# A change to a kernel

A Trainium2 kernel in Tile for eight cores. Each change is traced through the code before it is run; then its result is given, and at the end why.

## The inputs

From the reference program:

~~~python
kernel_name = 'mk_perceiver_d1_seqx_r2_2c8477'
~~~

The reference program's inputs, by name, type and shape, before any split over the cores:

~~~text
x: bfloat16 [1, 512, 512]
ctx_1024: bfloat16 [1, 8192, 512]
L0_xattn_w_sim: bfloat16 [1536]
L0_xattn_b_sim: bfloat16 [1]
L0_xattn_W_qv: bfloat16 [2048, 512]
L0_xattn_b_qv: bfloat16 [512]
L0_attn_Wq: bfloat16 [512, 1024]
L0_attn_bq: bfloat16 [1024]
L0_attn_Wk: bfloat16 [512, 256]
L0_attn_bk: bfloat16 [256]
L0_attn_Wv: bfloat16 [512, 256]
L0_attn_bv: bfloat16 [256]
L0_attn_Wo: bfloat16 [1024, 512]
L0_attn_bo: bfloat16 [512]
L0_ffn_gate_w: bfloat16 [512, 8]
L0_ffn_sh_gate: bfloat16 [512, 1024]
L0_ffn_sh_up: bfloat16 [512, 1024]
L0_ffn_sh_down: bfloat16 [1024, 512]
L0_ffn_rt_gate: bfloat16 [8, 512, 1024]
L0_ffn_rt_up: bfloat16 [8, 512, 1024]
L0_ffn_rt_down: bfloat16 [8, 1024, 512]
~~~

## The kernel

This version passes the check below.

~~~python
import numpy as np
import concourse.bass as bass
from concourse import mybir
from contextlib import ExitStack
AX = ("core_a", "core_b", "hbm")
GROUPS = [list(range(8))]
BF = mybir.dt.bfloat16
F32 = mybir.dt.float32
I32 = mybir.dt.int32
ACTF = mybir.ActivationFunctionType
ALU = mybir.AluOpType
AXX = mybir.AxisListType.X
CAP = 128
WARM0 = 10
def input_shard_spec():
    return {
        "ctx_1024": (None, AX, None),
        "L0_ffn_rt_gate": (AX, None, None),
        "L0_ffn_rt_up": (AX, None, None),
        "L0_ffn_rt_down": (AX, None, None),
    }
def _consts():
    p = np.arange(128)
    ident = np.eye(128, dtype=np.float32)
    e16 = (p[:, None] % 16 == np.arange(16)[None, :]).astype(np.float32)
    ustrict = (p[:, None] < p[None, :]).astype(np.float32)
    iota = np.broadcast_to(p[None, :].astype(np.float32), (128, 128)).copy()
    expand = np.zeros((128, 128), np.float32)
    for q in range(16):
        expand[q, q::16] = 1.0
    rot = np.zeros((128, 128), np.float32)
    for m in range(128):
        if m % 64 < 32:
            rot[m + 32, m] = -1.0
        else:
            rot[m - 32, m] = 1.0
    d = 64
    inv = (1.0 / (np.float32(10000.0) ** (np.arange(0, d, 2, dtype=np.float32) / np.float32(d)))).astype(np.float32)
    rope = np.zeros((8, 128, 2, 2, 64), np.float32)
    mask = np.zeros((8, 128, 128), np.float32)
    for s in range(8):
        pos = np.array([c * 128 + s * 16 + q for c in range(4) for q in range(16)], np.float32)
        ang = (pos[:, None] * inv[None, :]).astype(np.float32)
        cs = np.concatenate([np.cos(ang), np.cos(ang)], -1).T
        sn = np.concatenate([np.sin(ang), np.sin(ang)], -1).T
        for k, sc in ((0, 1.0), (1, 0.125)):
            for h in range(2):
                rope[s, 64 * h : 64 * h + 64, k, 0] = cs * sc
                rope[s, 64 * h : 64 * h + 64, k, 1] = sn * sc
        for q in range(16):
            mask[s, q, :] = np.where(np.arange(128) <= s * 16 + q, 0.0, -1e30)
    return ident, e16, ustrict, iota, expand, rot, rope, mask
def kernel(tc, ins, outs):
    nc = tc.nc
    import ml_dtypes
    b16 = ml_dtypes.bfloat16
    ident_n, e16_n, us_n, iota_n, exp_n, rot_n, rope_n, mask_n = _consts()
    c_id = nc.inline_tensor(ident_n.astype(b16), name="c_id")
    c_bf = nc.inline_tensor(np.concatenate([us_n, iota_n, exp_n, rot_n, e16_n], axis=1).astype(b16), name="c_bf")
    c_f32 = nc.inline_tensor(np.concatenate([ident_n, e16_n], axis=1).astype(np.float32), name="c_f32")
    eid_n = np.broadcast_to(np.arange(8, dtype=np.float32)[:, None, None], (8, 128, 1))
    c_rope = nc.inline_tensor(np.concatenate([rope_n.reshape(8, 128, 256), eid_n], axis=2).copy(), name="c_rope")
    c_mask = nc.inline_tensor(mask_n.astype(b16), name="c_mask")
    pid = nc.sync.partition_id()
    x = ins["x"][0]
    ctx = ins["ctx_1024"][0]
    wsim = ins["L0_xattn_w_sim"]
    mm = nc.tensor.matmul
    V, A, G = nc.vector, nc.scalar, nc.gpsimd
    st = ExitStack()
    ET = mybir.EngineType
    with st, tc.manual_schedule(engines={ET.PE, ET.Activation, ET.DVE, ET.SP}):
        sb = st.enter_context(tc.sbuf_pool(name="sb", bufs=1))
        wk = st.enter_context(tc.sbuf_pool(name="wk", bufs=2))
        es1 = ExitStack()
        p1 = es1.enter_context(tc.sbuf_pool(name="p1", bufs=1))
        ps_s = st.enter_context(tc.psum_pool(name="ps_s", bufs=4))
        ps_t = st.enter_context(tc.psum_pool(name="ps_t", bufs=2))
        ps_o = st.enter_context(tc.psum_pool(name="ps_o", bufs=2))
        def S(name):
            return ps_s.tile([128, 512], F32, name=name, tag="s")
        def T(name, dt=BF):
            return ps_t.tile([128, 1024 if dt == BF else 512], dt, name=name, tag="t")
        def O(name):
            return ps_o.tile([128, 512], F32, name=name, tag="o")
        dma = nc.sync.dma_start
        xt = [p1.tile([128, 512], BF, name=f"xt{c}") for c in range(4)]
        ct = [p1.tile([128, 2, 512], BF, name=f"ct{j}") for j in range(4)]
        cv = ctx.rearrange("(p j) d -> p j d", j=8)
        identt = sb.tile([128, 128], BF, name="identt")
        w12 = sb.tile([12, 128], BF, name="w12")
        dma(out=xt[0][:], in_=x[0:128, :])
        dma(out=xt[1][:], in_=x[128:256, :])
        dma(out=identt[:], in_=c_id[:, :])
        dma(out=xt[2][:], in_=x[256:384, :])
        dma(out=xt[3][:], in_=x[384:512, :])
        dma(out=w12[:], in_=wsim.rearrange("(k p) -> k p", p=128))
        for h in range(4):
            dma(out=ct[h][:], in_=cv[:, 2 * h : 2 * h + 2, :])
        xo = sb.tile([64, 512], BF, name="xo")
        for c in range(4):
            dma(out=xo[16 * c : 16 * c + 16, :], in_=x[bass.ds(pid * 16 + c * 128, 16), :])
        w1b = p1.tile([128, 512], BF, name="w1b")
        dma(out=w1b[:], in_=wsim[0:512].partition_broadcast(128))
        cf = sb.tile([128, 144], F32, name="cf")
        dma(out=cf[:], in_=c_f32[:, :])
        cbf = sb.tile([128, 528], BF, name="cbf")
        dma(out=cbf[:], in_=c_bf[:, :])
        wqv = p1.tile([128, 17, 512], BF, name="wqv")
        wv_v = ins["L0_xattn_W_qv"][:, :].rearrange("(c p) n -> p c n", p=128)
        G.memset(wqv[:, 16, :], 0.0)
        for h in range(4):
            dma(out=wqv[:, 4 * h : 4 * h + 4, :], in_=wv_v[:, 4 * h : 4 * h + 4, :])
        dma(out=wqv[0:1, 16, :], in_=ins["L0_xattn_b_qv"][None, :])
        wkk = sb.tile([128, 5, 256], BF, name="wkk")
        wvv = sb.tile([128, 5, 256], BF, name="wvv")
        wq = sb.tile([128, 5, 1024], BF, name="wq")
        wkr = sb.tile([128, 5, 256], BF, name="wkr")
        wqp = sb.tile([128, 5, 1024], BF, name="wqp")
        for t_, nm, bn in ((wkk, "L0_attn_Wk", "L0_attn_bk"), (wvv, "L0_attn_Wv", "L0_attn_bv")):
            G.memset(t_[:, 4, :], 0.0)
            dma(out=t_[:, 0:4, :], in_=ins[nm][:, :].rearrange("(c p) n -> p c n", p=128))
            dma(out=t_[0:1, 4, :], in_=ins[bn][None, :])
        rope = sb.tile([128, 257], F32, name="rope")
        dma(out=rope[:], in_=c_rope[bass.ds(pid, 1), :, :].rearrange("a p f -> (a p) f"))
        ropv = rope[:, 0:256].rearrange("p (k s t) -> p k s t", k=2, s=2)
        eid = rope[:, 256:257]
        mrow = sb.tile([128, 128], BF, name="mrow")
        dma(out=mrow[:], in_=c_mask[bass.ds(pid, 1), :, :].rearrange("a p f -> (a p) f"))
        gwb = sb.tile([128, 4, 8], BF, name="gwb")
        dma(out=gwb[:], in_=ins["L0_ffn_gate_w"][:, :].rearrange("(c p) n -> p c n", p=128), allow_slow_non_contiguous=True)
        G.memset(wq[:, 4, :], 0.0)
        dma(out=wq[:, 0:4, :], in_=ins["L0_attn_Wq"][:, :].rearrange("(c p) n -> p c n", p=128))
        dma(out=wq[0:1, 4, :], in_=ins["L0_attn_bq"][None, :])
        wo = sb.tile([128, 9, 512], BF, name="wo")
        G.memset(wo[:, 8, :], 0.0)
        shg = sb.tile([128, 4, 1024], BF, name="shg")
        shu = sb.tile([128, 4, 1024], BF, name="shu")
        shd = sb.tile([128, 8, 512], BF, name="shd")
        rtg = sb.tile([128, 4, 1024], BF, name="rtg")
        rtu = sb.tile([128, 4, 1024], BF, name="rtu")
        rtd = sb.tile([128, 8, 512], BF, name="rtd")
        def load_o():
            wo_v = ins["L0_attn_Wo"][:, :].rearrange("(b h g d) n -> h d b g n", b=2, h=2, g=4)
            for hh in range(2):
                for b in range(2):
                    dma(out=wo[64 * hh : 64 * hh + 64, 4 * b : 4 * b + 4, :], in_=wo_v[hh, :, b])
            dma(out=wo[0:1, 8, :], in_=ins["L0_attn_bo"][None, :])
        def load_m(t_, src):
            dma(out=t_[:], in_=src.rearrange("(c p) n -> p c n", p=128))
        ident = identt[:]
        ustr = cbf[:, 0:128]
        iota = cbf[:, 128:256]
        expd = cbf[:, 256:384]
        rotm = cbf[:, 384:512]
        e16 = cbf[:, 512:528]
        identf = cf[:, 0:128]
        e16f = cf[:, 128:144]
        A.preload_act_table_set("natural_log_exp_and_others")
        ones = sb.tile([128, 128], BF, name="ones")
        V.memset(ones[:], 1.0)
        wrm = sb.tile([128, 512], BF, name="wrm")
        V.memset(wrm[:], 0.0)
        def warm(n):
            w_ = S("warm")
            for _ in range(n):
                mm(w_[:, 0:512], lhsT=wrm[:, 0:128], rhs=wrm[:], start=True, stop=True)
        warm(WARM0)
        onesd = sb.tile([128, 128], BF, name="onesd")
        V.memset(onesd[:], 1.0 / 512.0)
        onesf = sb.tile([128, 128], F32, name="onesf")
        V.memset(onesf[:], 1.0)
        epst = sb.tile([128, 1], F32, name="epst")
        V.memset(epst[:], 1e-5)
        wf = sb.tile([128, 3, 4], F32, name="wf")
        w2f, w3f = wf[:, 1, :], wf[:, 2, :]
        gwf = sb.tile([128, 4, 8], F32, name="gwf")
        G.tensor_copy(gwf[:], gwb[:])
        e64 = sb.tile([128, 4, 64], BF, name="e64")
        G.memset(e64[:], 0.0)
        for c in range(4):
            G.tensor_copy(e64[:, c, 16 * c : 16 * c + 16], e16)
        def rstd(out, var, P):
            A.activation(out, var, ACTF.Ln, bias=epst[0:P, :])
            A.activation(out, out, ACTF.Exp, scale=-0.5)
        def ln_stat(src, P, name):
            b6 = wk.tile([P, 6], F32, name=name + "_b6", tag="b6")
            mv = sb.tile([P, 2], F32, name=name + "_mv")
            rs = sb.tile([P, 1], F32, name=name + "_rs")
            V.bn_stats(b6[:], src)
            V.bn_aggr(mv[:], b6[:])
            return mv, rs
        def ln_rs(st_, P=128):
            rstd(st_[1][:], st_[0][:, 1:2], P)
        def ln_norm(dst, src, st_):
            V.tensor_scalar(dst, src, st_[0][:, 0:1], st_[1][:, 0:1], op0=ALU.subtract, op1=ALU.mult)
        hc = [p1.tile([128, 512], BF, name=f"hc{c}") for c in range(4)]
        gT = [p1.tile([128, 4, 256], BF, name=f"gT{h}") for h in range(2)]
        cT = [p1.tile([128, 4, 512], BF, name=f"cT{h}") for h in range(2)]
        def ctx_transpose(j2, pool, engs):
            dst = cT[j2 // 2][:, :, (j2 % 2) * 256 : (j2 % 2) * 256 + 256]
            for q_ in range(2):
                t = pool[0].tile([128, 1024], BF, name="ctp", tag=pool[1])
                for d_ in range(2):
                    for jj in range(2):
                        nc.tensor.transpose(t[:, (d_ * 2 + jj) * 128 : (d_ * 2 + jj + 1) * 128], ct[j2][:, jj, (2 * q_ + d_) * 128 : (2 * q_ + d_) * 128 + 128], ident)
                engs[q_](dst[:, 2 * q_ : 2 * q_ + 2], t[:, 0:512].rearrange("p (d k) -> p d k", d=2))
        def hc_transpose(h):
            for q_ in range(2):
                t = (ps_o if h else ps_s).tile([128, 1024], BF, name="htp", tag="o" if h else "s")
                for d_ in range(2):
                    dc = 2 * q_ + d_
                    for c in range(2):
                        nc.tensor.transpose(t[:, d_ * 256 + c * 128 : d_ * 256 + c * 128 + 128], hc[2 * h + c][:, dc * 128 : dc * 128 + 128], ident)
                for d_ in range(2):
                    dc = 2 * q_ + d_
                    if q_ == 0:
                        V.tensor_scalar(gT[h][:, dc, :], t[:, d_ * 256 : d_ * 256 + 256], w3f[:, dc : dc + 1], w2f[:, dc : dc + 1], op0=ALU.mult, op1=ALU.add)
                    else:
                        A.activation(gT[h][:, dc, :], t[:, d_ * 256 : d_ * 256 + 256], ACTF.Identity, scale=w3f[:, dc : dc + 1], bias=w2f[:, dc : dc + 1])
        nmh = sb.tile([128, 4, 2], F32, name="nmh")
        negm = sb.tile([128, 4], F32, name="negm")
        lsum = sb.tile([128, 4], F32, name="lsum")
        lsh = sb.tile([128, 4, 2], F32, name="lsh")
        sts, pts, pTs = {}, {}, {}
        def smm(c, h):
            s = sts[c, h] = S("s")
            for dc in range(4):
                mm(s[:], lhsT=gT[c // 2][:, dc, (c % 2) * 128 : (c % 2) * 128 + 128], rhs=cT[h][:, dc, :], start=(dc == 0), stop=(dc == 3))
            V.tensor_reduce(nmh[:, c, h : h + 1], s[:], axis=AXX, op=ALU.max, negate=True)
        def sexp(c):
            V.tensor_tensor(negm[:, c : c + 1], nmh[:, c, 0:1], nmh[:, c, 1:2], op=ALU.min)
            pts[c] = [wk.tile([128, 512], BF, name=f"pt{h}", tag=f"pt{h}") for h in range(2)]
            for h in range(2):
                A.activation(pts[c][h][:], sts[c, h][:], ACTF.Exp, bias=negm[:, c : c + 1], accum_out=lsh[:, c, h : h + 1])
        def ptrans(c):
            pTs[c] = []
            for h, eng in ((0, V.tensor_copy), (1, A.copy)):
                tp = T("ptp")
                for j in range(4):
                    nc.tensor.transpose(tp[:, j * 128 : j * 128 + 128], pts[c][h][:, j * 128 : j * 128 + 128], ident)
                pT = wk.tile([128, 4, 128], BF, name=f"pT{h}", tag=f"pT{h}", bufs=3)
                eng(pT[:].rearrange("p a b -> p (a b)"), tp[:, 0:512])
                pTs[c].append(pT)
        def pv(c, sl=slice(0, 512)):
            o = O("o")
            for j in range(8):
                mm(o[:, 0 : sl.stop - sl.start], lhsT=pTs[c][j // 4][:, j % 4, :], rhs=ct[j // 2][:, j % 2, sl], start=(j == 0), stop=(j == 7))
            return o
        a1 = sb.tile([128, 4], F32, name="a1")
        def a1_dot(c):
            junk = wk.tile([128, 512], BF, name="junk", tag="junk")
            V.scalar_tensor_tensor(junk[:], hc[c][:], 1.0, w1b[:], op0=ALU.mult, op1=ALU.mult, accum_out=a1[:, c : c + 1])
        wqb = sb.tile([128, 8], BF, name="wqb")
        wob = sb.tile([128, 9], BF, name="wob")
        wqs = sb.tile([128, 8], F32, name="wqs")
        wos = sb.tile([128, 9], F32, name="wos")
        def row_sum(dst, w, ks, eng):
            k0 = 4 if dst is wqs else 0
            for k in ks:
                if eng is A:
                    junk = wk.tile([128, 512], BF, name="junka", tag="junka")
                    A.activation(junk[:], w[:, k, :], ACTF.Copy, accum_out=dst[:, k - k0 : k - k0 + 1])
                else:
                    V.tensor_reduce(dst[:, k - k0 : k - k0 + 1], w[:, k, :], axis=AXX, op=ALU.add)
        def reorder_q(b, h):
            V.tensor_copy(
                wqp[:, :, b * 512 : b * 512 + 512].rearrange("p k (g h d) -> p k h g d", g=4, h=2)[:, :, h],
                wq[:, :, b * 512 + h * 256 : b * 512 + h * 256 + 256].rearrange("p k (g d) -> p k g d", g=4),
            )
        pt_, po_, VC, AC = (ps_t, "t"), (ps_o, "o"), V.tensor_copy, A.copy
        s0 = ln_stat(xt[0][:], 128, "lx0")
        ln_rs(s0)
        s1 = ln_stat(xt[1][:], 128, "lx1")
        ln_rs(s1)
        ln_norm(hc[0][:], xt[0][:], s0)
        ln_norm(hc[1][:], xt[1][:], s1)
        s2 = ln_stat(xt[2][:], 128, "lx2")
        wt = T("wt")
        nc.tensor.transpose(wt[:, 0:12], w12[:], ident[0:12, 0:12])
        V.tensor_copy(wf[:].rearrange("p k c -> p (k c)"), wt[:, 0:12])
        hc_transpose(0)
        warm(1)
        ctx_transpose(0, pt_, (VC, AC))
        ctx_transpose(1, po_, (VC, VC))
        ln_rs(s2)
        s3 = ln_stat(xt[3][:], 128, "lx3")
        ln_rs(s3)
        ln_norm(hc[2][:], xt[2][:], s2)
        warm(1)
        smm(0, 0)
        ctx_transpose(2, pt_, (VC, AC))
        ln_norm(hc[3][:], xt[3][:], s3)
        smm(1, 0)
        ctx_transpose(3, pt_, (VC, AC))
        hc_transpose(1)
        smm(0, 1)
        sexp(0)
        smm(1, 1)
        sexp(1)
        a1_dot(0)
        so = ln_stat(xo[:], 64, "lo")
        smm(2, 0)
        ptrans(0)
        smm(2, 1)
        sexp(2)
        a1_dot(1)
        smm(3, 0)
        ptrans(1)
        smm(3, 1)
        sexp(3)
        msend = sb.tile([128, 4], F32, name="msend")
        V.tensor_scalar_mul(msend[:], negm[:], -1.0)
        mall = sb.tile([128, 8, 4], F32, name="mall")
        with tc.collective(replica_groups=GROUPS, shared_outs=[mall[:]], sems=1) as cc:
            inc = cc.remote_dma_broadcast_einops(mall[:], msend[:], remote_sem=cc.sems[0], repeat="R p f -> S p R f")
            cc.wait_inc(cc.sems[0], inc, acquire=[mall[:]])
        ptrans(2)
        o0 = pv(0)
        mg = sb.tile([128, 4], F32, name="mg")
        V.tensor_reduce(mg[:], mall[:].rearrange("p r c -> p c r"), axis=AXX, op=ALU.max)
        wgt = sb.tile([128, 4], F32, name="wgt")
        V.tensor_tensor(wgt[:], msend[:], mg[:], op=ALU.subtract)
        G.tensor_copy(wo[0:1, 0, 0:1], mall[0:1, 0, 0:1])
        load_o()
        load_m(shg, ins["L0_ffn_sh_gate"][:, :])
        A.activation(wgt[:], wgt[:], ACTF.Exp)
        osA = p1.tile([128, 3, 516], BF, name="osA")
        osB = p1.tile([128, 1, 516], BF, name="osB")
        V.tensor_tensor(lsum[:], lsh[:, :, 0], lsh[:, :, 1], op=ALU.add)
        lw = sb.tile([128, 4], F32, name="lw")
        V.tensor_tensor(lw[:], lsum[:], wgt[:], op=ALU.mult)
        ptrans(3)
        V.tensor_scalar_mul(osA[:, 0, 0:512], o0[:], wgt[:, 0:1])
        for os_, sl in ((osA, slice(0, 3)), (osB, slice(3, 4))):
            G.memset(os_[:, :, 514:516], 0.0)
            G.tensor_copy(os_[:, :, 512], lw[:, sl])
            G.tensor_tensor(os_[:, :, 513], lw[:, sl], os_[:, :, 512], op=ALU.subtract)
        a1_dot(2)
        a1_dot(3)
        M = sb.tile([128, 4], F32, name="M")
        V.tensor_tensor(M[:], mg[:], a1[:], op=ALU.add)
        mx1 = sb.tile([128, 1], F32, name="mx1")
        V.tensor_reduce(mx1[:], M[:], axis=AXX, op=ALU.max)
        ln_rs(so, 64)
        o1 = pv(1)
        o2 = pv(2)
        t = T("mxT", F32)
        nc.tensor.transpose(t[0:1, 0:128], mx1[:], identf)
        mxp = sb.tile([128, 1], F32, name="mxp")
        G.memset(mxp[:], 0.0)
        V.tensor_reduce(mxp[0:1, :], t[0:1, 0:128], axis=AXX, op=ALU.max)
        hco = sb.tile([64, 512], BF, name="hco")
        ln_norm(hco[:], xo[:], so)
        row_sum(wqs, wqv, (4, 5), V)
        A.activation(osA[:, 1, 0:512], o1[:], ACTF.Copy, scale=wgt[:, 1:2])
        row_sum(wqs, wqv, (8, 9, 10, 11), A)
        o3a = pv(3, slice(0, 256))
        t = T("mxB", F32)
        mm(t[:, 0:1], lhsT=onesf[:], rhs=mxp[:], start=True, stop=True)
        o3b = pv(3, slice(256, 512))
        nmx = sb.tile([128, 1], F32, name="nmx")
        V.tensor_scalar_mul(nmx[:], t[:, 0:1], -1.0)
        eb = sb.tile([128, 4], BF, name="eb")
        A.activation(eb[:], M[:], ACTF.Exp, bias=nmx[:, 0:1])
        V.tensor_scalar_mul(osA[:, 2, 0:512], o2[:], wgt[:, 2:3])
        A.activation(osB[:, 0, 0:256], o3a[:, 0:256], ACTF.Copy, scale=wgt[:, 3:4])
        V.tensor_scalar_mul(osB[:, 0, 256:512], o3b[:, 0:256], wgt[:, 3:4])
        t = T("hb", F32)
        for dc in range(4):
            for c in range(4):
                mm(t[:, dc : dc + 1], lhsT=hc[c][:, dc * 128 : dc * 128 + 128], rhs=eb[:, c : c + 1], start=(c == 0), stop=(c == 3))
        for c in range(4):
            mm(t[:, 4:5], lhsT=ones[:], rhs=eb[:, c : c + 1], start=(c == 0), stop=(c == 3))
        fT = sb.tile([128, 17, 64], BF, name="fT")
        G.memset(fT[:, 16, :], 1.0)
        tT = T("hcoT")
        for dc in range(4):
            nc.tensor.transpose(tT[:, dc * 64 : dc * 64 + 64], hco[:, dc * 128 : dc * 128 + 128], ident[0:64, 0:64])
        re = sb.tile([128, 1], F32, name="re")
        V.reciprocal(re[:], t[:, 4:5])
        hcbar = sb.tile([128, 4], F32, name="hcbar")
        V.tensor_scalar_mul(hcbar[:], t[:, 0:4], re[:, 0:1])
        V.tensor_copy(fT[:, 0:4, :].rearrange("p a b -> p (a b)"), tT[:, 0:256])
        V.tensor_tensor(fT[:, 12:16, :], fT[:, 0:4, :], hcbar[:].unsqueeze(2).to_broadcast([128, 4, 64]), op=ALU.mult)
        row_sum(wqs, wqv, (6, 7), V)
        V.tensor_scalar_mul(wqb[:], wqs[:], 1.0 / 512.0)
        row_sum(wos, wo, (0, 1, 2, 3, 4, 5, 6, 7, 8), A)
        orA = p1.tile([128, 3, 516], BF, name="orA")
        orB = p1.tile([128, 1, 516], BF, name="orB")
        with tc.collective(replica_groups=GROUPS, shared_outs=[orA[:], orB[:]], sems=2) as cc:
            SZ = {"S": 8, "R": 8, "q": 16}
            incA = cc.remote_dma_broadcast_einops(orA[:], osA[:], remote_sem=cc.sems[0], rearrange="R (S q) c f -> S (R q) c f", sizes=SZ)
            incB = cc.remote_dma_broadcast_einops(orB[:], osB[:], remote_sem=cc.sems[1], rearrange="R (S q) c f -> S (R q) c f", sizes=SZ)
            cc.wait_inc(cc.sems[0], incA, acquire=[orA[:]])
            cc.wait_inc(cc.sems[1], incB, acquire=[orB[:]])
        mps = O("mps")
        x1ps = O("x1ps")
        def mean1(stop):
            for k in range(4, 12):
                mm(mps[:, 0:64], lhsT=wqb[:, k - 4 : k - 3].to_broadcast([128, 128]), rhs=fT[:, k, :], start=False, stop=(stop and k == 11), skip_group_check=True)
        first = True
        for n in range(4):
            mm(x1ps[:, n * 64 : n * 64 + 64], lhsT=xo[:, n * 128 : n * 128 + 128], rhs=ident[0:64, 0:64], start=first, stop=False, skip_group_check=True)
            first = False
        for k in [16, 0, 1, 2, 3, 12, 13, 14, 15]:
            for n in range(4):
                mm(x1ps[:, n * 64 : n * 64 + 64], lhsT=wqv[:, k, n * 128 : n * 128 + 128], rhs=fT[:, k, :], start=False, stop=False, skip_group_check=True)
        x1b = sb.tile([128, 256], BF, name="x1b")
        V.tensor_copy(x1b[:], x1ps[:, 0:256])
        for dc in range(4):
            mm(mps[:, 0:64], lhsT=onesd[:], rhs=x1b[:, dc * 64 : dc * 64 + 64], start=(dc == 0), stop=False, skip_group_check=True)
        reorder_q(0, 0)
        reorder_q(0, 1)
        warm(3)
        hq = T("hq", F32)
        rl = sb.tile([128, 64], F32, name="rl")
        hqv = hq[:, 0:256].rearrange("p (d t) -> p d t", d=4)
        for cs, or_ in ((range(0, 3), orA), (range(3, 4), orB)):
            c0, c1 = cs[0], cs[-1] + 1
            sl = slice(16 * c0, 16 * c1)
            for c in cs:
                for u_ in range(2):
                    mm(hq[:, 256 + 16 * c : 272 + 16 * c], lhsT=or_[:, c - c0, 512 + u_ : 513 + u_].to_broadcast([128, 128]), rhs=e16, start=(u_ == 0), stop=(u_ == 1))
            for dc in range(4):
                for c in cs:
                    mm(hq[:, dc * 64 + c * 16 : dc * 64 + c * 16 + 16], lhsT=or_[:, c - c0, dc * 128 : dc * 128 + 128], rhs=e16, start=True, stop=True)
            w_ = 16 * (c1 - c0)
            V.reciprocal(rl[:, sl], hq[:, 256 + 16 * c0 : 256 + 16 * c1])
            V.tensor_tensor(fT[:, 4:8, sl], hqv[:, :, sl], rl[:, sl].unsqueeze(1).to_broadcast([128, 4, w_]), op=ALU.mult)
            V.tensor_tensor(fT[:, 8:12, sl], fT[:, 4:8, sl], fT[:, 0:4, sl], op=ALU.mult)
            warm(2 if c0 == 0 else 0)
        G.tensor_copy(shu[0:1, 0, 0:1], orB[0:1, 0, 0:1])
        load_m(shu, ins["L0_ffn_sh_up"][:, :])
        mean1(True)
        mean_s = sb.tile([128, 64], F32, name="mean_s")
        A.copy(mean_s[:], mps[:, 0:64])
        for k in range(4, 12):
            for n in range(4):
                mm(x1ps[:, n * 64 : n * 64 + 64], lhsT=wqv[:, k, n * 128 : n * 128 + 128], rhs=fT[:, k, :], start=False, stop=(k == 11), skip_group_check=True)
        def rs_cols(d, name):
            sq = sb.tile([128, 256], BF, name=name + "sq")
            A.activation(sq[:], d[:].rearrange("p c t -> p (c t)"), ACTF.Square)
            t = T(name + "st", F32)
            warm(2)
            for dc in range(4):
                mm(t[:, 0:64], lhsT=onesd[:], rhs=sq[:, dc * 64 : dc * 64 + 64], start=(dc == 0), stop=(dc == 3))
            warm(3)
            rs = sb.tile([128, 64], F32, name=name + "rs")
            rstd(rs[:], t[:, 0:64], 128)
            return rs[:].unsqueeze(1).to_broadcast([128, 4, 64])
        d1 = sb.tile([128, 4, 64], F32, name="d1")
        V.tensor_tensor(d1[:], x1ps[:, 0:256].rearrange("p (c t) -> p c t", c=4), mean_s[:].unsqueeze(1).to_broadcast([128, 4, 64]), op=ALU.subtract)
        rs1 = rs_cols(d1, "l1")
        reorder_q(1, 0)
        reorder_q(1, 1)
        G.tensor_scalar_mul(wob[:], wos[:], 1.0 / 512.0)
        x1T = sb.tile([128, 5, 64], BF, name="x1T")
        G.memset(x1T[:, 4, :], 1.0)
        V.tensor_tensor(x1T[:, 0:4, :], d1[:], rs1, op=ALU.mult)
        ks = wkk[:].rearrange("p k (h two r) -> p (k h) two r", two=2, r=32)
        kd = wkr[:].rearrange("p k (h two r) -> p (k h) two r", two=2, r=32)
        G.tensor_scalar_mul(kd[:, :, 0, :], ks[:, :, 1, :], -1.0)
        G.tensor_copy(kd[:, :, 1, :], ks[:, :, 0, :])
        KO = [4, 0, 1, 2, 3]
        kps = O("kps")
        for r, w_ in ((0, wkk), (1, wkr)):
            for b in range(2):
                for n_, kc in enumerate(KO):
                    mm(kps[:, r * 128 + b * 64 : r * 128 + b * 64 + 64], lhsT=w_[:, kc, b * 128 : b * 128 + 128], rhs=x1T[:, kc, :], start=(n_ == 0), stop=(n_ == 4))
        ksend = sb.tile([128, 2, 64], BF, name="ksend")
        vsend = sb.tile([64, 256], BF, name="vsend")
        k1_ = sb.tile([128, 2, 64], F32, name="k1_")
        k2_ = sb.tile([128, 2, 64], F32, name="k2_")
        kv_ = kps[:, 0:256].rearrange("p (r b t) -> p r b t", r=2, b=2)
        V.tensor_tensor(k1_[:], kv_[:, 0], ropv[:, 0, 0, :].unsqueeze(1).to_broadcast([128, 2, 64]), op=ALU.mult)
        V.tensor_tensor(k2_[:], kv_[:, 1], ropv[:, 0, 1, :].unsqueeze(1).to_broadcast([128, 2, 64]), op=ALU.mult)
        V.tensor_tensor(ksend[:], k1_[:], k2_[:], op=ALU.add)
        qb = sb.tile([128, 2, 4, 2, 4, 16], BF, name="qb")
        G.memset(qb[:], 0.0)
        qs = sb.tile([128, 2, 256], BF, name="qs")
        q1 = sb.tile([128, 2, 4, 64], F32, name="q1")
        q2 = sb.tile([128, 2, 4, 64], F32, name="q2")
        qrp_ = [S("qrp0"), S("qrp1")]
        def q_mm(b):
            for g in range(4):
                for n_, kc in enumerate(KO):
                    mm(qps_[b][:, g * 64 : g * 64 + 64], lhsT=wqp[:, kc, (b * 4 + g) * 128 : (b * 4 + g) * 128 + 128], rhs=x1T[:, kc, :], start=(n_ == 0), stop=(n_ == 4))
        def q_rope(b):
            V.tensor_tensor(q1[:, b], qps_[b][:, 0:256].rearrange("p (g t) -> p g t", g=4), ropv[:, 1, 0, :].unsqueeze(1).to_broadcast([128, 4, 64]), op=ALU.mult)
            V.tensor_tensor(q2[:, b], qrp_[b][:, 0:256].rearrange("p (g t) -> p g t", g=4), ropv[:, 1, 1, :].unsqueeze(1).to_broadcast([128, 4, 64]), op=ALU.mult)
            for hh, eng in ((0, V), (1, G)):
                sl = slice(64 * hh, 64 * hh + 64)
                eng.tensor_tensor(
                    qb[sl, b, :, hh],
                    q1[sl, b].rearrange("p g (c q) -> p c g q", c=4),
                    q2[sl, b].rearrange("p g (c q) -> p c g q", c=4),
                    op=ALU.add,
                )
        qps_ = [S("qps0"), S("qps1")]
        q_mm(0)
        q_mm(1)
        def q_pre(b):
            A.copy(qs[:, b, :], qps_[b][:, 0:256])
            mm(qrp_[b][:, 0:256], lhsT=rotm, rhs=qs[:, b, :], start=True, stop=True)
        vps = O("vps")
        q_pre(0)
        for n_, kc in enumerate(KO):
            if n_ == 3:
                q_pre(1)
            mm(vps[0:64, 0:256], lhsT=x1T[:, kc, :], rhs=wvv[:, kc, :], start=(n_ == 0), stop=(n_ == 4))
        q_rope(0)
        A.copy(vsend[:], vps[0:64, 0:256])
        q_rope(1)
        kall = sb.tile([128, 8, 128], BF, name="kall")
        vall = sb.tile([128, 4, 256], BF, name="vall")
        with tc.collective(replica_groups=GROUPS, shared_outs=[kall[:], vall[:]], sems=2) as cc:
            inc = cc.remote_dma_broadcast_einops(kall[:], ksend[:].rearrange("p b t -> p (b t)"), remote_sem=cc.sems[0], repeat="R p f -> S p R f")
            inc2 = cc.remote_dma_broadcast_einops(vall[:], vsend[:], remote_sem=cc.sems[1], repeat="R (c q) f -> S (R q) c f", sizes={"R": 8, "q": 16, "c": 4})
            cc.wait_inc(cc.sems[0], inc, acquire=[kall[:]])
            cc.wait_inc(cc.sems[1], inc2, acquire=[vall[:]])
        G.tensor_copy(shd[0:1, 0, 0:1], vall[0:1, 0, 0:1])
        load_m(shd, ins["L0_ffn_sh_down"][:, :])
        load_m(rtg, ins["L0_ffn_rt_gate"][0])
        load_m(rtu, ins["L0_ffn_rt_up"][0])
        x1s = sb.tile([128, 256], F32, name="x1s")
        A.copy(x1s[:], x1ps[:, 0:256])
        ot = sb.tile([128, 2, 4, 64], BF, name="ot")
        kview = kall[:].rearrange("p r (b c q) -> p b c r q", b=2, c=4)
        avp = O("avp")
        lap = O("lap")
        ott = ot[:].rearrange("p b g t -> p (b g) t")
        sat, pat, PTt, las = {}, {}, {}, {}
        def at_a(c):
            n = (c + 1) * 128
            for b in range(2):
                s = sat[c, b] = S("sa")
                mm(s[:, c * 128 : n], lhsT=expd, rhs=mrow[:], start=True, stop=False, skip_group_check=True)
                mm(s[:, 0:n], lhsT=qb[:, b, c].rearrange("p h g q -> p (h g q)"), rhs=kview[:, b, 0 : c + 1], start=False, stop=True, skip_group_check=True)
        def at_b(c):
            n = (c + 1) * 128
            pat[c] = [wk.tile([128, 512], BF, name=f"p_{b}", tag=f"p_{b}", bufs=3) for b in range(2)]
            las[c] = []
            nms = []
            for b in range(2):
                nm = wk.tile([128, 1], F32, name="nm", tag="nm", bufs=4)
                V.tensor_reduce(nm[:], sat[c, b][:, 0:n], axis=AXX, op=ALU.max, negate=True)
                nms.append(nm)
            for b in range(2):
                if c >= 2:
                    A.activation(pat[c][b][:, 0:n], sat[c, b][:, 0:n], ACTF.Exp, bias=nms[b][:])
                else:
                    la = wk.tile([128, 1], F32, name="la", tag="la", bufs=4)
                    A.activation(pat[c][b][:, 0:n], sat[c, b][:, 0:n], ACTF.Exp, bias=nms[b][:], accum_out=la[:])
                    las[c].append(la)
        def at_c(c):
            n = (c + 1) * 128
            PTt[c] = []
            if c < 2:
                for b in range(2):
                    V.reciprocal(las[c][b][:], las[c][b][:])
                    V.tensor_scalar_mul(pat[c][b][:, 0:n], pat[c][b][:, 0:n], las[c][b][:, 0:1])
            for b in range(2):
                tp = T("ptt")
                PT = wk.tile([128, 4, 128], BF, name=f"PT{b}", tag=f"PT{b}", bufs=3)
                for k in range(c + 1):
                    nc.tensor.transpose(tp[:, k * 128 : k * 128 + 128], pat[c][b][:, k * 128 : k * 128 + 128], ident)
                src = tp[:, 0:n].rearrange("p (k q) -> p k q", q=128)
                if b == 0:
                    V.tensor_copy(PT[:, 0 : c + 1, :], src)
                else:
                    A.copy(PT[:, 0 : c + 1, :], src)
                PTt[c].append(PT)
        def at_d(c, av, la, c0, w_):
            for b in range(2):
                for hh in range(2):
                    sl = slice(64 * hh, 64 * hh + 64)
                    for dst, is_l in ((av, False), (la, True)) if la is not None else ((av, False),):
                        dv = dst[sl, 0 : 8 * w_].rearrange("p (b g c q) -> p b c g q", b=2, g=4, q=16)[:, b, c - c0]
                        for k in range(c + 1):
                            rhs = PTt[c][b][:, k, hh * 64 : hh * 64 + 64].rearrange("p (g q) -> p g q", g=4)
                            lhsT = ones[:, 0:64] if is_l else vall[:, k, (2 * b + hh) * 64 : (2 * b + hh) * 64 + 64]
                            mm(dv, lhsT=lhsT, rhs=rhs, start=(k == 0), stop=(k == c), skip_group_check=True)
        def at_e(av, la, c0, w_):
            rla = sb.tile([128, 8 * w_], F32, name=f"rla{c0}")
            A.activation(rla[:], la[:, 0 : 8 * w_], ACTF.Ln)
            A.activation(rla[:], rla[:], ACTF.Exp, scale=-1.0)
            V.tensor_tensor(ott[:, :, 16 * c0 : 16 * c0 + w_], av[:, 0 : 8 * w_].rearrange("p (bg t) -> p bg t", t=w_), rla[:].rearrange("p (bg t) -> p bg t", t=w_), op=ALU.mult)
        at_a(3)
        at_b(3)
        at_a(2)
        at_b(2)
        warm(2)
        at_c(3)
        at_a(1)
        at_b(1)
        warm(2)
        at_c(2)
        at_a(0)
        at_b(0)
        at_d(3, avp, lap, 2, 32)
        at_c(1)
        at_d(2, avp, lap, 2, 32)
        av2 = S("av2")
        warm(2)
        at_c(0)
        at_e(avp, lap, 2, 32)
        at_d(1, av2, None, 0, 32)
        warm(1)
        at_d(0, av2, None, 0, 32)
        warm(1)
        V.tensor_copy(ott[:, :, 0:32], av2[:, 0:256].rearrange("p (bg t) -> p bg t", t=32))
        warm(1)
        x2ps = S("x2ps")
        mps2 = O("mps2")
        first = True
        for k in range(9):
            rhs = ot[:, (k - 1) // 4, (k - 1) % 4, :] if k else ones[:, 0:64]
            mm(mps2[:, 0:64], lhsT=wob[:, (k + 8) % 9 : (k + 8) % 9 + 1].to_broadcast([128, 128]), rhs=rhs, start=(k == 0), stop=(k == 8))
        g1 = sb.tile([128, 4, 64], F32, name="g1")
        V.tensor_tensor(g1[:], d1[:], mps2[:, 0:64].unsqueeze(1).to_broadcast([128, 4, 64]), op=ALU.subtract)
        for k in range(9):
            rhs = ot[:, (k - 1) // 4, (k - 1) % 4, :] if k else ones[:, 0:64]
            for n in range(4):
                mm(x2ps[:, n * 64 : n * 64 + 64], lhsT=wo[:, (k + 8) % 9, n * 128 : n * 128 + 128], rhs=rhs, start=first, stop=(k == 8), skip_group_check=True)
                first = False
        x2b = sb.tile([128, 256], BF, name="x2b")
        x2s = sb.tile([128, 256], F32, name="x2s")
        x2lo = sb.tile([128, 256], BF, name="x2lo")
        d2 = sb.tile([128, 4, 64], F32, name="d2")
        V.tensor_tensor(d2[:], x2ps[:, 0:256].rearrange("p (c t) -> p c t", c=4), g1[:], op=ALU.add)
        es1.close()
        p3 = st.enter_context(tc.sbuf_pool(name="p3", bufs=1, reuse_waits="tile"))
        rs2 = rs_cols(d2, "l2")
        xnb = p3.tile([128, 4, 64], BF, name="xnb")
        V.tensor_tensor(xnb[:], d2[:], rs2, op=ALU.mult)
        xnf = p3.tile([128, 4, 64], F32, name="xnf")
        V.tensor_tensor(xnf[:], d2[:], rs2, op=ALU.mult)
        xrow = p3.tile([64, 512], BF, name="xrow")
        for h_, eng in ((0, A.copy), (1, V.tensor_copy)):
            t = T("xnr")
            for dc in range(2):
                nc.tensor.transpose(t[0:64, dc * 128 : dc * 128 + 128], xnb[:, 2 * h_ + dc, :], ident)
            eng(xrow[:, 256 * h_ : 256 * h_ + 256], t[0:64, 0:256])
        A.preload_act_table_set("exp_and_others")
        lg = S("lg")
        for dc in range(4):
            mm(lg[0:64, 0:8], lhsT=xnf[:, dc, :], rhs=gwf[:, dc, :], start=(dc == 0), stop=(dc == 3))
        lgs = p3.tile([64, 8], F32, name="lgs")
        V.tensor_copy(lgs[:], lg[0:64, 0:8])
        mx8 = p3.tile([64, 8], F32, name="mx8")
        V.max(mx8[:], lgs[:])
        ix8 = p3.tile([64, 8], mybir.dt.uint32, name="ix8")
        V.max_index(ix8[:], mx8[:], lgs[:])
        route = p3.tile([64, 4], BF, name="route")
        G.memset(route[:], 0.0)
        V.tensor_copy(route[:, 1:2], mx8[:, 0:1])
        V.tensor_copy(route[:, 0:1], ix8[:, 0:1])
        V.tensor_tensor(route[:, 2:3], mx8[:, 0:1], route[:, 1:2], op=ALU.subtract)
        xall = p3.tile([128, 4, 512], BF, name="xall")
        rall = p3.tile([128, 4, 4], BF, name="rall")
        with tc.collective(replica_groups=GROUPS, shared_outs=[xall[:], rall[:]], sems=2) as cc:
            i2 = cc.remote_dma_broadcast_einops(xall[:], xrow[:], remote_sem=cc.sems[0], repeat="R (c q) f -> S (R q) c f", sizes={"R": 8, "q": 16, "c": 4})
            i3 = cc.remote_dma_broadcast_einops(rall[:], route[:], remote_sem=cc.sems[1], repeat="R (c q) f -> S (R q) c f", sizes={"R": 8, "q": 16, "c": 4})
            cc.wait_inc(cc.sems[0], i2, acquire=[xall[:]])
            cc.wait_inc(cc.sems[1], i3, acquire=[rall[:]])
        sg, su = O("sg"), O("su")
        for ps_, w_ in ((sg, shg), (su, shu)):
            for i in range(8):
                for dc in range(4):
                    mm(ps_[:, i * 64 : i * 64 + 64], lhsT=w_[:, dc, i * 128 : i * 128 + 128], rhs=xnb[:, dc, :], start=(dc == 0), stop=(dc == 3))
        fb = O("fb")
        def shared_down(i0, i1):
            for i in range(i0, i1):
                mm(fb[0:64, :], lhsT=sact[:, i, :], rhs=shd[:, i, :], start=(i == 0), stop=False, skip_group_check=True)
        sth = p3.tile([128, 512], F32, name="sth")
        A.activation(sth[:], sg[:], ACTF.Tanh, scale=0.5)
        warm(8)
        msk = p3.tile([128, 4], BF, name="msk")
        V.tensor_scalar(msk[:], rall[:, :, 0], eid, None, op0=ALU.is_equal)
        scr = p3.tile([128, 4], F32, name="scr")
        V.tensor_tensor(scr[:], rall[:, :, 1], rall[:, :, 2], op=ALU.add)
        A.activation(scr[:], scr[:], ACTF.Tanh, scale=0.5)
        xsc = [p3.tile([128, 512], BF, name=f"xsc{c}") for c in range(4)]
        t = T("pos", F32)
        mm(t[:, 0:4], lhsT=ustr, rhs=msk[:], start=True, stop=False, skip_group_check=True)
        mm(t[:, 1:4], lhsT=ones[:], rhs=msk[:, 0:3], start=False, stop=False, skip_group_check=True)
        mm(t[:, 2:4], lhsT=ones[:], rhs=msk[:, 0:2], start=False, stop=False, skip_group_check=True)
        mm(t[:, 3:4], lhsT=ones[:], rhs=msk[:, 0:1], start=False, stop=True, skip_group_check=True)
        G.tensor_copy(rtd[0:1, 0, 0:1], rall[0:1, 0, 0:1])
        load_m(rtd, ins["L0_ffn_rt_down"][0])
        big = p3.tile([128, 4], F32, name="big")
        V.tensor_scalar(big[:], msk[:], -4096.0, 4096.0, op0=ALU.mult, op1=ALU.add)
        V.tensor_scalar(scr[:], scr[:], 0.5, 0.5, op0=ALU.mult, op1=ALU.add)
        V.tensor_scalar_mul(xsc[0][:], xall[:, 0, :], scr[:, 0:1])
        for c in (2, 3):
            A.activation(xsc[c][:], xall[:, c, :], ACTF.Copy, scale=scr[:, c : c + 1])
        pos = p3.tile([128, 4], F32, name="pos")
        V.tensor_tensor(pos[:], t[:, 0:4], big[:], op=ALU.add)
        def dispatch(k, pool, mid, after_xs):
            sel = pool.tile([128, 4, CAP], BF, name=f"sel{k}")
            if k:
                pk = pool.tile([128, 4], F32, name=f"pk{k}")
                V.tensor_scalar_add(pk[:], pos[:], -float(CAP) * k)
            else:
                pk = pos
            for c in range(4):
                V.tensor_scalar(sel[:, c, :], iota[:, 0:CAP], pk[:, c : c + 1], None, op0=ALU.is_equal)
                if k == 0 and c == 0:
                    V.tensor_scalar_mul(xsc[1][:], xall[:, 1, :], scr[:, 1:2])
            xs = [T("xs", F32), T("xs", F32)]
            for n_, c in enumerate((0, 1, 2, 3)):
                for dc in range(4):
                    mm(xs[dc // 2][:, (dc % 2) * CAP : (dc % 2) * CAP + CAP], lhsT=xsc[c][:, dc * 128 : dc * 128 + 128], rhs=sel[:, c, :], start=(n_ == 0 and dc % 2 == 0), stop=(n_ == 3), skip_group_check=True)
            xsT = [pool.tile([128, 2, CAP], BF, name=f"xsT{k}_{h}") for h in range(2)]
            V.tensor_copy(xsT[0][:].rearrange("p a b -> p (a b)"), xs[0][:, 0 : 2 * CAP])
            after_xs()
            A.copy(xsT[1][:].rearrange("p a b -> p (a b)"), xs[1][:, 0 : 2 * CAP])
            actT = [pool.tile([128, 2, CAP], BF, name=f"actT{k}_{i}") for i in range(4)]
            yp = [O("yp"), T("yp", F32)]
            def down(i2):
                for i in range(2):
                    I = i2 * 2 + i
                    for h in range(2):
                        mm(yp[h][0:CAP, 0:256], lhsT=actT[i2][:, i, :], rhs=rtd[:, I, h * 256 : h * 256 + 256], start=(I == 0), stop=(I == 7))
            for i2 in range(4):
                g, u = S("g"), S("u")
                for t_, w_ in ((g, rtg), (u, rtu)):
                    for i in range(2):
                        for dc in range(4):
                            I = i2 * 2 + i
                            mm(t_[:, i * CAP : i * CAP + CAP], lhsT=w_[:, dc, I * 128 : I * 128 + 128], rhs=xsT[dc // 2][:, dc % 2, :], start=(dc == 0), stop=(dc == 3))
                gv, uv = g[:, 0 : 2 * CAP], u[:, 0 : 2 * CAP]
                th = pool.tile([128, 2 * CAP], F32, name=f"th{k}_{i2}")
                A.activation(th[:], gv, ACTF.Tanh, scale=0.5)
                V.scalar_tensor_tensor(th[:], th[:], 1.0, gv, op0=ALU.add, op1=ALU.mult)
                V.tensor_tensor(actT[i2][:].rearrange("p a b -> p (a b)"), th[:], uv, op=ALU.mult)
                if i2 == 0:
                    stp = T("stp")
                    for c in range(4):
                        nc.tensor.transpose(stp[0:CAP, c * 128 : c * 128 + 128], sel[:, c, :], ident)
                    selT = pool.tile([128, 4, 128], BF, name=f"selT{k}")
                    A.copy(selT[0:CAP].rearrange("p a b -> p (a b)"), stp[0:CAP, 0:512])
                else:
                    down(i2 - 1)
            mid()
            down(3)
            y = pool.tile([128, 512], BF, name=f"y{k}")
            V.tensor_scalar_mul(y[0:CAP, 0:256], yp[0][0:CAP, 0:256], 0.5)
            A.activation(y[0:CAP, 256:512], yp[1][0:CAP, 0:256], ACTF.Copy, scale=0.5)
            return selT, y
        sact = p3.tile([128, 8, 64], BF, name="sact")
        def after_xs():
            V.scalar_tensor_tensor(sth[:], sth[:], 1.0, sg[:], op0=ALU.add, op1=ALU.mult)
            V.scalar_tensor_tensor(sact[:].rearrange("p a b -> p (a b)"), sth[:], 0.5, su[:], op0=ALU.mult, op1=ALU.mult)
            V.tensor_tensor(x2s[:], x2ps[:, 0:256], x1s[:], op=ALU.add)
            G.tensor_copy(x2b[:], x2s[:])
            G.tensor_tensor(x2lo[:], x2s[:], x2b[:], op=ALU.subtract)
        def mid():
            shared_down(0, 3)
        selT, y = dispatch(0, p3, mid, after_xs)
        shared_down(3, 4)
        psd = [p3.tile([128, 2, 512], BF, name=f"psd{h}") for h in range(2)]
        for c in range(4):
            pp = S("pp")
            mm(pp[:], lhsT=selT[0:CAP, c, :], rhs=y[0:CAP, :], start=True, stop=True)
            if c % 2:
                A.copy(psd[c // 2][:, c % 2, :], pp[:])
            else:
                V.tensor_copy(psd[c // 2][:, c % 2, :], pp[:])
        prv = [p3.tile([128, 2, 512], BF, name=f"prv{h}") for h in range(2)]
        with tc.collective(replica_groups=GROUPS, shared_outs=[prv[0][:], prv[1][:]], sems=2) as cc:
            SZ = {"S": 8, "R": 8, "q": 16}
            incs = [cc.remote_dma_broadcast_einops(prv[h][:], psd[h][:], remote_sem=cc.sems[h], rearrange="R (S q) c f -> S (R q) c f", sizes=SZ) for h in range(2)]
            for h in range(2):
                cc.wait_inc(cc.sems[h], incs[h], acquire=[prv[h][:]])
        shared_down(4, 8)
        for dc in range(4):
            for x_ in (x2b, x2lo):
                mm(fb[0:64, dc * 128 : dc * 128 + 128], lhsT=x_[:, dc * 64 : dc * 64 + 64], rhs=ident, start=False, stop=(dc == 3 and x_ is x2lo), skip_group_check=True)
        base = p3.tile([64, 512], F32, name="base")
        A.copy(base[:], fb[0:64, :])
        fsend = [p3.tile([64, 512], BF, name=f"fsend{h}") for h in range(2)]
        fin = [p3.tile([128, 2, 512], BF, name=f"fin{h}") for h in range(2)]
        for h in range(2):
            rs_ = slice(32 * h, 32 * h + 32)
            fp = O("fp")
            for c in (2 * h, 2 * h + 1):
                mm(fp[rs_, :], lhsT=e64[:, c, rs_], rhs=prv[h][:, c % 2, :], start=(c % 2 == 0), stop=(c % 2 == 1))
            V.tensor_tensor(fsend[h][rs_, :], fp[rs_, :], base[rs_, :], op=ALU.add)
        with tc.collective(replica_groups=GROUPS, shared_outs=[fin[0][:], fin[1][:]], sems=2) as cc:
            incs = [cc.remote_dma_broadcast_einops(fin[h][:], fsend[h][32 * h : 32 * h + 32, :], remote_sem=cc.sems[h], repeat="R (c q) f -> S (R q) c f", sizes={"R": 8, "q": 16, "c": 2}) for h in range(2)]
            for h in range(2):
                cc.wait_inc(cc.sems[h], incs[h], acquire=[fin[h][:]])
        for h in range(2):
            dma(out=outs[0][0][256 * h : 256 * h + 256, :].rearrange("(c p) d -> p c d", p=128), in_=fin[h][:])
~~~

## The check

Each version is built for the chip and then run in the instruction-level simulator with its race detector on. The run must end, and the outputs must be finite and agree with the reference within bounds. A version can fail by a data race, a semaphore race, a deadlock, NaN or inf, wrong values, a read of memory that it has not written, or a refusal by the build. The simulator fills memory that was never written with NaN and refuses most reads of bytes that still belong to an earlier tile. Tile gives a tile its slot at its first write; tiles of one tag take their slots in the order in which the code first writes them, while other ready work may be reordered; a deadlock over slots is found when the kernel is built.

## Change 1, to the kernel above

~~~diff
--- before.py
+++ after.py
@@ -687,6 +687,8 @@
         mm(t[:, 1:4], lhsT=ones[:], rhs=msk[:, 0:3], start=False, stop=False, skip_group_check=True)
         mm(t[:, 2:4], lhsT=ones[:], rhs=msk[:, 0:2], start=False, stop=False, skip_group_check=True)
         mm(t[:, 3:4], lhsT=ones[:], rhs=msk[:, 0:1], start=False, stop=True, skip_group_check=True)
+        for c in range(4):
+            mm(t[0:1, 4:5], lhsT=msk[:, c : c + 1], rhs=ones[:, 0:1], start=False, stop=(c == 3), skip_group_check=True)
         G.tensor_copy(rtd[0:1, 0, 0:1], rall[0:1, 0, 0:1])
         load_m(rtd, ins["L0_ffn_rt_down"][0])
         big = p3.tile([128, 4], F32, name="big")
@@ -695,12 +697,14 @@
         V.tensor_scalar_mul(xsc[0][:], xall[:, 0, :], scr[:, 0:1])
         for c in (2, 3):
             A.activation(xsc[c][:], xall[:, c, :], ACTF.Copy, scale=scr[:, c : c + 1])
+        cnti = p3.tile([1, 1], I32, name="cnti")
+        A.copy(cnti[:], t[0:1, 4:5])
         pos = p3.tile([128, 4], F32, name="pos")
         V.tensor_tensor(pos[:], t[:, 0:4], big[:], op=ALU.add)
         def dispatch(k, pool, mid, after_xs):
-            sel = pool.tile([128, 4, CAP], BF, name=f"sel{k}")
+            sel = pool.tile([128, 4, CAP], BF, name=f"sel{k}", tag=f"sel{min(k, 1)}")
             if k:
-                pk = pool.tile([128, 4], F32, name=f"pk{k}")
+                pk = pool.tile([128, 4], F32, name=f"pk{k}", tag=f"pk{min(k, 1)}")
                 V.tensor_scalar_add(pk[:], pos[:], -float(CAP) * k)
             else:
                 pk = pos
@@ -712,11 +716,11 @@
             for n_, c in enumerate((0, 1, 2, 3)):
                 for dc in range(4):
                     mm(xs[dc // 2][:, (dc % 2) * CAP : (dc % 2) * CAP + CAP], lhsT=xsc[c][:, dc * 128 : dc * 128 + 128], rhs=sel[:, c, :], start=(n_ == 0 and dc % 2 == 0), stop=(n_ == 3), skip_group_check=True)
-            xsT = [pool.tile([128, 2, CAP], BF, name=f"xsT{k}_{h}") for h in range(2)]
+            xsT = [pool.tile([128, 2, CAP], BF, name=f"xsT{k}_{h}", tag=f"xsT{min(k, 1)}_{h}") for h in range(2)]
             V.tensor_copy(xsT[0][:].rearrange("p a b -> p (a b)"), xs[0][:, 0 : 2 * CAP])
             after_xs()
             A.copy(xsT[1][:].rearrange("p a b -> p (a b)"), xs[1][:, 0 : 2 * CAP])
-            actT = [pool.tile([128, 2, CAP], BF, name=f"actT{k}_{i}") for i in range(4)]
+            actT = [pool.tile([128, 2, CAP], BF, name=f"actT{k}_{i}", tag=f"actT{min(k, 1)}_{i}") for i in range(4)]
             yp = [O("yp"), T("yp", F32)]
             def down(i2):
                 for i in range(2):
@@ -731,7 +735,7 @@
                             I = i2 * 2 + i
                             mm(t_[:, i * CAP : i * CAP + CAP], lhsT=w_[:, dc, I * 128 : I * 128 + 128], rhs=xsT[dc // 2][:, dc % 2, :], start=(dc == 0), stop=(dc == 3))
                 gv, uv = g[:, 0 : 2 * CAP], u[:, 0 : 2 * CAP]
-                th = pool.tile([128, 2 * CAP], F32, name=f"th{k}_{i2}")
+                th = pool.tile([128, 2 * CAP], F32, name=f"th{k}_{i2}", tag=f"th{min(k, 1)}_{i2}")
                 A.activation(th[:], gv, ACTF.Tanh, scale=0.5)
                 V.scalar_tensor_tensor(th[:], th[:], 1.0, gv, op0=ALU.add, op1=ALU.mult)
                 V.tensor_tensor(actT[i2][:].rearrange("p a b -> p (a b)"), th[:], uv, op=ALU.mult)
@@ -739,13 +743,13 @@
                     stp = T("stp")
                     for c in range(4):
                         nc.tensor.transpose(stp[0:CAP, c * 128 : c * 128 + 128], sel[:, c, :], ident)
-                    selT = pool.tile([128, 4, 128], BF, name=f"selT{k}")
+                    selT = pool.tile([128, 4, 128], BF, name=f"selT{k}", tag=f"selT{min(k, 1)}")
                     A.copy(selT[0:CAP].rearrange("p a b -> p (a b)"), stp[0:CAP, 0:512])
                 else:
                     down(i2 - 1)
             mid()
             down(3)
-            y = pool.tile([128, 512], BF, name=f"y{k}")
+            y = pool.tile([128, 512], BF, name=f"y{k}", tag=f"y{min(k, 1)}")
             V.tensor_scalar_mul(y[0:CAP, 0:256], yp[0][0:CAP, 0:256], 0.5)
             A.activation(y[0:CAP, 256:512], yp[1][0:CAP, 0:256], ACTF.Copy, scale=0.5)
             return selT, y
@@ -757,17 +761,34 @@
             G.tensor_copy(x2b[:], x2s[:])
             G.tensor_tensor(x2lo[:], x2s[:], x2b[:], op=ALU.subtract)
         def mid():
-            shared_down(0, 3)
+            cnt_.append(nc.values_load(cnti[0:1, 0:1], engines=(ET.PE, ET.Activation, ET.DVE), min_val=0, max_val=512))
+            shared_down(0, 1)
+        cnt_ = []
         selT, y = dispatch(0, p3, mid, after_xs)
-        shared_down(3, 4)
         psd = [p3.tile([128, 2, 512], BF, name=f"psd{h}") for h in range(2)]
-        for c in range(4):
-            pp = S("pp")
-            mm(pp[:], lhsT=selT[0:CAP, c, :], rhs=y[0:CAP, :], start=True, stop=True)
-            if c % 2:
-                A.copy(psd[c // 2][:, c % 2, :], pp[:])
-            else:
-                V.tensor_copy(psd[c // 2][:, c % 2, :], pp[:])
+        def unpermute(parts, add=False):
+            for c in range(4):
+                pp = S("pp")
+                for n_, (selT_, y_) in enumerate(parts):
+                    mm(pp[:], lhsT=selT_[0:CAP, c, :], rhs=y_[0:CAP, :], start=(n_ == 0), stop=(n_ == len(parts) - 1))
+                dst = psd[c // 2][:, c % 2, :]
+                if add:
+                    V.tensor_tensor(dst, dst, pp[:], op=ALU.add)
+                elif c % 2:
+                    A.copy(dst, pp[:])
+                else:
+                    V.tensor_copy(dst, pp[:])
+        def nop():
+            pass
+        NCH = (512 + CAP - 1) // CAP
+        with tc.If(cnt_[0] > CAP, preferred_fallthrough_block=False) as cmp:
+            unpermute([(selT, y), dispatch(1, p3, nop, nop)])
+            with tc.If(cnt_[0] > 2 * CAP, preferred_fallthrough_block=False):
+                for k in range(2, NCH):
+                    unpermute([dispatch(k, p3, nop, nop)], add=True)
+        with cmp.Else():
+            unpermute([(selT, y)])
+        shared_down(1, 4)
         prv = [p3.tile([128, 2, 512], BF, name=f"prv{h}") for h in range(2)]
         with tc.collective(replica_groups=GROUPS, shared_outs=[prv[0][:], prv[1][:]], sems=2) as cc:
             SZ = {"S": 8, "R": 8, "q": 16}
~~~

### Trace

1. The hunks, in the diff's order.
   - Four matmuls into `t[0:1, 4:5]` of the "pos" PSUM tile (tag "t").
   - New SBUF tile `cnti` [1,1] int32 and an `A.copy` from PSUM into it.
   - Tags `sel`, `pk`, `xsT`, `actT`, `th`, `selT`, `y` with `min(k, 1)` in pool p3.
   - `mid` now does `values_load` on PE, Activation and DVE, and `shared_down(0, 1)` in place of `(0, 3)`.
   - `unpermute` replaces the loop that writes `psd`; an If, a nested If and an Else choose its parts; `shared_down(1, 4)` moves after them.

2. Count matmuls: shapes and bits. `lhsT=msk[:, c:c+1]` is [128,1] bf16 and `rhs=ones[:, 0:1]` is [128,1] bf16, so the output is [1,1] fp32 with K=128. Do the `start=False` writes add onto stale data in column 4? The first matmul, on `t[:, 0:4]`, has `start=True` and covers all 128 partitions. The Trainium skill's PSUM page says that such a matmul clears the bits of the whole 2 KiB bank on the quadrants it writes. Column 4 therefore has a clear bit: c=0 overwrites, and c=1, 2, 3 add. The three matmuls between touch only columns 1 to 3. The result is the total of mask ones, an integer of at most 512, exact in fp32.

3. Readers of that bank. `A.copy(cnti[:], t[0:1, 4:5])` reads the bank on ScalarE, while `V.tensor_tensor(pos[:], t[:, 0:4], big[:], ...)` reads it on VectorE. Could they collide? Both access one tile, and Tile serializes a same-bank pair of two engines within a tensor. Both come after all PE writes through tracked dependencies. Writing int32 to SBUF from ScalarE is a 4-byte, aligned output, and the value is a whole number.

4. Tag "t", two slots. First writes run xnr, xnr, pos, xs0, xs1, stp, yp1. If the xnr tiles hold slots 0 and 1, pos takes 0, xs0 takes 1, and xs1 takes 0 after `pos` and `cnti` are read. Does the new reader make a cycle? `A.copy(cnti)` needs only the pos matmuls, and stands in ACT order before anything that waits on xs. The PE then proceeds. Later stp and yp1 take the slots freed by the two xsT copies.

5. Tag "o", two slots. sg and su hold both until `after_xs` reads them into `sth` and `sact`. First writes then: `yp[0]` in `down(0)` at i2=1 takes one; `fb` in `mid` takes the other. `y`'s VectorE copy frees yp. Inside the If, `dispatch(1)` allocates another `O("yp")`, with `fb` still live: one slot is free, so it fits; k=2 and k=3 each reuse it after the previous `y`. Afterwards `fp` for h=0 takes that slot, and `base` releases fb for h=1. No hold-and-wait appears.

6. fb accumulation across the branch. `shared_down` with i=0 has `start=True`; then `(1, 4)`, `(4, 8)` and the x2 matmuls accumulate. Does any branch matmul clear fb's bits? A start clears only its own bank, and two live tiles never share a bank. The ranges 0, 1–3, 4–7 cover all eight chunks once.

7. Tag "s", four slots. Each i2 uses g and u, released by `scalar_tensor_tensor` and `tensor_tensor`; x2ps is released in `after_xs` of `dispatch(0)`. In the branch, `dispatch(1)` is evaluated as a list element before `unpermute` is entered, so pp tiles come after all g/u. Each pp is freed by its copy or add.

8. Tags in p3. For k=0 names end in 0; k=1, 2, 3 share the "1" slots with one buffer each. Does k=2 overwrite something k=1 still needs? `selT` and `y` of k=1 are read in the first `unpermute`, which precedes the nested If in the code; k=3 starts after k=2's `unpermute`. sel, xsT, actT and th are consumed inside their own dispatch. `selT`/`y` of k=0 live under tag 0 and stay intact for both branches.

9. Space. New bytes per partition: sel 1024, pk 16, xsT 1024, actT 2048, th 4096, selT 1024, y 1024, cnti a few, about 10.3 KB. The existing p3 tiles come to about 41 KB, so about 52 KB, against about 55 KB for the closed p1 whose place they can take. sb is about 121 KB and wk about 27 KB; the sum is near 200 KB of about 208 KiB, with more than 5 KiB to spare.

10. Branch values. `pk = pos - 128 k` and unselected tokens carry +4096, so k=1..3 match positions 128..511 only. `NCH` is 4, so `range(2, 4)` covers k=2 and 3. Above 128 tokens the first `unpermute` sums two products in one pp, with start on n_=0 and stop on n_=1. With `add=True`, VectorE reads one SBUF and one PSUM input, which is legal.

11. Are psd bytes written on every path? The If's first `unpermute` writes c=0..3, which covers psd[0] and psd[1] fully; the Else does the same. So the collective's read has a writer either way. `psd`'s first write falls inside a branch, so its slot and the waits on p1's old tiles are set there; Tile tracks these and issues the semaphores, though the printed lines do not show how it joins branches.

12. Register values. `values_load(cnti[0:1, 0:1], ...)` reads bytes written by `A.copy`, which stands earlier; range 0..512 contains every count. The branch bodies use only PE, Activation and DVE: `nop` removes the GpSimd work of `after_xs`, and no DMA is issued inside. Those are exactly the engines given. `cnt_ = []` precedes `dispatch(0)`, where `mid` is called, so `cnt_[0]` exists at the If.

13. Cores can take different branches. Do they then disagree on collectives? Both collectives after it stand outside the If, so every core issues the same ones.

14. Weighing. No step leaves a certain fault. The riskiest new access is the count at `t[0:1, 4:5]` with `start=False`, closed by the `start=True` on `t[:, 0:4]`; behind it stands the first write of psd inside a conditional block, covered by both branches writing it. The forecast is that the version passes, with some doubt over how the builder handles the If.

Verdict before the run: it passes the check (chance of passing: 77 in 100).

### Result

The version deadlocked.

~~~text
concourse.bass_interp.DeadlockException: Deadlock detected!
Tile yp_1554 (needed by I-1520, BassTileConditionalBlock from kernel.py::784) is waiting for a slot of tag 'o' of pool 'ps_o' (bufs=2); only 1 of that tag's slots is held (by fb_1309), but this control-flow block can't start until as many are free as its body uses.
If the tiles on a line above must be live at the same time, raise bufs= for their tag or give some of them another tag.
Core 0, ins I-2021, InstMatmult from kernel.py::675 deadlocked waiting for instruction I-1520, BassTileConditionalBlock from kernel.py::784 to start in instruction I-2021
Core 0, ins I-2022, InstMatmult from kernel.py::675 deadlocked waiting for instruction I-2021, InstMatmult from kernel.py::675 to start in instruction I-2022
Core 0, ins I-2023, InstMatmult from kernel.py::675 deadlocked waiting for instruction I-2022, InstMatmult from kernel.py::675 to start in instruction I-2023
Core 0, ins I-2028, InstRemoteDMABroadcastHostgenTriggerAnt from kernel.py::795 deadlocked waiting for instruction I-1999, InstTensorTensor from kernel.py::776 to complete in instruction I-2028
Core 0, ins I-2028, InstRemoteDMABroadcastHostgenTriggerAnt from kernel.py::795 deadlocked waiting for instruction I-2014, InstTensorCopy from kernel.py::778 to complete in instruction I-2028
Core 0, ins I-2028, InstRemoteDMABroadcastHostgenTriggerAnt from kernel.py::795 deadlocked waiting for instruction I-2011, InstTensorCopy from kernel.py::780 to complete in instruction I-2028
Core 0, ins I-2028, InstRemoteDMABroadcastHostgenTriggerAnt from kernel.py::795 deadlocked waiting for instruction I-1673, InstTensorCopy from kernel.py::780 to complete in instruction I-2028
Core 0, ins I-2028, InstRemoteDMABroadcastHostgenTriggerAnt from kernel.py::795 deadlocked waiting for instruction I-1677, InstTensorCopy from kernel.py::778 to complete in instruction I-2028
[cut]
~~~

## Trying a fix

The message says that the conditional block I-1520 waits for tag 'o' (bufs=2): fb_1309 holds one slot, and the block needs as many free as its body uses. Recounted, the If arm writes `O("yp")` in `dispatch(1)`, `dispatch(2)` and `dispatch(3)`, three tiles over two slots, so both must be free. `shared_down(0, 1)` in `mid` first writes `fb` before the block. Its last reader, `A.copy(base[:], fb[0:64, :])`, follows `shared_down(1, 4)`, whose matmuls I-2021 to I-2023 wait behind the block: a cycle. Step 5 counted only tiles live together. A repair must leave `fb` unwritten until the join. Moving chunk 0 there needs no extra PSUM bank, whereas a third 'o' buffer would exceed eight banks. The list is cut.

~~~diff
--- before.py
+++ after.py
@@ -763,5 +763,4 @@
         def mid():
             cnt_.append(nc.values_load(cnti[0:1, 0:1], engines=(ET.PE, ET.Activation, ET.DVE), min_val=0, max_val=512))
-            shared_down(0, 1)
         cnt_ = []
         selT, y = dispatch(0, p3, mid, after_xs)
@@ -789,5 +788,5 @@
         with cmp.Else():
             unpermute([(selT, y)])
-        shared_down(1, 4)
+        shared_down(0, 4)
         prv = [p3.tile([128, 2, 512], BF, name=f"prv{h}") for h in range(2)]
         with tc.collective(replica_groups=GROUPS, shared_outs=[prv[0][:], prv[1][:]], sems=2) as cc:
~~~

With `fb` first written after the join, sg, su and the first yp are all released before the block, so both 'o' slots are free. Later `fb` and `fp` take one each, and the chunks 0 to 3 and 4 to 7 still cover the sum once, starting with `start=True`. Tags 's' and 't' hold nothing across the block. The remaining risk is the first write of `psd` inside an arm, or another block rule that this deadlock hid; a pass is likelier. Chance of passing: 85 in 100.

The patched version passed the check.

The run confirms that with `fb` first written after the join the block can start; the patched version was not run on a chip. It does not isolate the slot count. The patch cures the fault for the check and keeps the branches. It gives up the overlap of chunk 0 with `dispatch(0)`. "A repair must leave `fb` unwritten until the join" is false: the arms' `yp` could take tag 's'.

## Why change 1 failed

The deciding rule comes from the message: a control-flow block starts only when each tag has as many slots as the whole body uses (at most `bufs`), free or held by tiles that the body itself uses, whatever is live at one time. That the three `yp` tiles count as two slots is the likely reading, from `bufs=2` and one slot held. The passing kernel was protected because it had no If and one `dispatch`, so `yp` and `fb` simply took the two slots.

On a chip. The build stops while the instructions are being ordered, so no program exists and nothing reaches a chip.

The trace in hindsight. Step 5 went wrong: "one slot is free, so it fits; k=2 and k=3 each reuse it after the previous `y`". It counted slots as straight-line code would, tile by tile, and assumed without checking that a block may start with fewer free slots than its body uses. Tile's conditional blocks are scheduled as a discrete unit that does not interleave with outside instructions, so `fb` cannot be released while the body runs. The code alone showed what the body allocates and what is live across it; that all the slots must be free at the start comes from the message, which prints no count.

"No hold-and-wait appears" in step 5 is false for the same reason, and step 14's "No step leaves a certain fault" repeats it. Step 7's tag "s" has no tile live across the block, as `x2ps` is released in `after_xs`; the message does not contradict that step. The doubt in step 11 over `psd`, first written inside a branch, did not come true: the patched version keeps that write there and passes. Step 9's new-byte sum recounts to 10256 plus `cnti`.

To carry over. When code moves into a Tile If, count for each pool tag the slots that the whole body uses, nested arms included and at most `bufs`, and compare with `bufs` less the tiles that are live across the block and not used in it. Tag "s" passes this test although its body allocates far more than four tiles, because none of its slots is held across the block.
